# A change to a kernel

A Trainium2 kernel in raw Bass. Each change is traced through the code before it is run; then its result is given, and at the end why.

## The inputs

The reference program's inputs, by name, type and shape:

~~~text
x: float32 [3125, 64]
src: int32 [53125]
dst: int32 [53125]
edge_attr_16: float32 [53125, 16]
L0_gnn_W1: float32 [64, 64]
L0_gnn_b1: float32 [64]
L0_gnn_W2: float32 [64, 64]
L0_gnn_b2: float32 [64]
L0_gnn_gamma: float32 [64]
L0_gnn_beta: float32 [64]
L1_gnn_W1: float32 [64, 256]
L1_gnn_b1: float32 [256]
L1_gnn_W2: float32 [256, 256]
L1_gnn_b2: float32 [256]
L1_gnn_W3: float32 [256, 64]
L1_gnn_b3: float32 [64]
L2_gnn_enc_W: float32 [64, 64]
L2_gnn_enc_b: float32 [64]
L2_gnn_msg_W1: float32 [3, 144, 64]
L2_gnn_msg_b1: float32 [3, 64]
L2_gnn_msg_W2: float32 [3, 64, 64]
L2_gnn_msg_b2: float32 [3, 64]
L2_gnn_gru_Wih: float32 [3, 64, 192]
L2_gnn_gru_Whh: float32 [3, 64, 192]
L2_gnn_gru_bih: float32 [3, 192]
L2_gnn_gru_bhh: float32 [3, 192]
L2_gnn_ro_W1: float32 [64, 64]
L2_gnn_ro_b1: float32 [64]
L2_gnn_ro_W2: float32 [64, 64]
L2_gnn_ro_b2: float32 [64]
L3_gnn_W1: float32 [64, 64]
L3_gnn_a_src1: float32 [64]
L3_gnn_a_dst1: float32 [64]
L3_gnn_b1: float32 [64]
L3_gnn_W2: float32 [64, 64]
L3_gnn_a_src2: float32 [64]
L3_gnn_a_dst2: float32 [64]
L3_gnn_b2: float32 [64]
~~~

## The kernel

This version passes the check below. Parts that the changes do not touch are left out, as marked.

~~~python
from contextlib import ExitStack
import concourse.bass as bass
from concourse import mybir
F32 = mybir.dt.float32
I32 = mybir.dt.int32
I16 = mybir.dt.int16
BF16 = mybir.dt.bfloat16
F8 = mybir.dt.float8e4
F8_WIDE = mybir.dt.float8e5
ALU = mybir.AluOpType
ACT = mybir.ActivationFunctionType
AX = mybir.AxisListType
P = 128
N, E, D = 3125, 53125, 64
NT = -(-N // P)
NP = NT * P
COLS, GROUPS = 8, 4
SPAN = COLS * GROUPS
L = -(-E // P)
L = -(-L // SPAN) * SPAN
EP = P * L
NG = L // COLS
TRIPS = L // SPAN
RING, QRING, ERING = 8, 4, 4
W = D + 1
WG = D + 2
WX = D + 3
HID = 256
EF = 16
CH = 512
NC = -(-NP // CH)
# ... lines 32 to 34 left out
NLAYER = 3
# ... lines 36 to 38 left out
NORM = [("std", "A"), ("norm", "V")]
PHASES = {
# ... lines 41 to 58 stand in the diff
    names = [name for name, _ in PHASES[phase]]
    return [(names[k], step - k) for step in range(NC + len(names) - 1) for k in reversed(range(len(names)))
            if 0 <= step - k < NC]
ORDER = [item for phase in PHASES for item in wave(phase)]
WHO = {name: who for stages in PHASES.values() for name, who in stages}
FILLED_AT, DONE_AT, _count = {}, {}, {"A": 0, "V": 0, "P": 0}
for _name, _c in ORDER:
# ... lines 66 to 73 stand in the diff
        self.banks = -(-self.u // 2)
    def mine(self, q):
# ... lines 76 to 93 left out
TILES = [range(0, 7), range(7, 13), range(13, 19), range(19, NT)]
HOT = (3, 3, 3, 3)
KEPT = (4, 3, 3, 3)
FIRST_FED = 1
TAKEN = [list(reversed(tiles)) for tiles in TILES]
FIRST_TILE, LAST_TILE = TAKEN[0][0], TAKEN[-1][-1]
KEPT_TILES = [t for q, n in enumerate(KEPT) for t in TILES[q][:n]]
PASSES = ([Pass(0, HOT, lent=(2, 2, 1, 1)), Pass(1, HOT, fed=KEPT)]
# ... lines 102 to 109 left out
for _k in range(len(PASSES)):
    for _g in range(NG):
        _s = (_k * NG + _g) % RING
# ... lines 113 to 118 stand in the diff
EIGHTH = L * EF // 8
COUNT_FROM, COUNT_TRIPS = 4, 6
# ... lines 121 to 127 left out
def tiles(c):
    return range(c * CH // P, min(NT, (c + 1) * CH // P))
def cols(c):
    return slice(c * CH, min(NP, (c + 1) * CH))
class Chain:
    def __init__(self, eng, sem):
        self.eng, self.sem, self.n = eng, sem, 0
    def link(self, ins):
        ins.then_inc(self.sem, 1)
        self.n += 1
        self.eng.wait_ge(self.sem, self.n)
    def mark(self, ins):
        ins.then_inc(self.sem, 1)
        self.n += 1
        return self.n
def build(nc, a, out):
    with ExitStack() as ctx:
        ctx.enter_context(nc.allow_non_contiguous_dma(reason="a few columns of one value per partition"))
        def sb(name, shape, dt=F32):
            return ctx.enter_context(nc.sbuf_tensor(name, shape, dt))
        def sem(name):
            return ctx.enter_context(nc.semaphore(name))
        def dram(name, shape, dt=F32):
            return nc.dram_tensor(name, shape, dt, kind="Internal").ap()
        tab = [dram(f"tab{k}", (NP, WG if k >= 5 else D)) for k in range(7)]
# ... lines 153 to 159 stand in the diff
        kept = [dram(f"kept{q}", (TRIPS * P, KEPT[q] * sum(HOT) * P), F8) for q in range(len(TILES))]
        ef_mix = dram("ef_mix", (len(COMBOS) * EF, L * P), BF16)
        hot_src = [dram(f"hot_src{n}", (TRIPS, sum(hot) * P), I16) for n, hot in enumerate(HOT_SETS)]
        big = sb("big", [P, 8 * NP])
        PLACE = {0: 0, 2: 1, 3: 2, 4: 3, 5: 4, 7: 5, 6: 6, 1: 7}
        FM = [big[:, PLACE[k] * NP:(PLACE[k] + 1) * NP] for k in range(8)]
        spans = sb("spans", [P, NP])
        src_i = sb("src_i", [P, L], I32)
        dst_f = sb("dst_f", [P, L + 1])
# ... lines 169 to 175 stand in the diff
        gN = nodes[:, NT * W:].rearrange("p (t d) -> p t d", t=NT)
        ringG = sb("ringG", [P, RING, COLS * WG])
        cold_max = COLS - min(HOT)
        edge_side = sb("edge_side", [P, QRING * COLS * D + ERING * cold_max * P // 2])
# ... lines 180 to 187 left out
        opener = sb("opener", [P, 256 + 3 * WG], BF16)
        q_row = sb("q_row", [P, NLAYER, D])
        ad_row = sb("ad_row", [P, 2, 2])
# ... lines 191 to 193 left out
        node_f = sb("node_f", [P, NT])
        edge_row = sb("edge_row", [P, NT])
        count = sb("count", [P, NT])
        first = sb("first", [P, NT])
        nxt = sb("nxt", [P, NT])
        has = sb("has", [P, NT])
        no_edge = sb("no_edge", [P, NT])
        deg = sb("deg", [P, NT])
        tmp = sb("tmp", [P, NT])
# ... lines 203 to 217 left out
        adN = sb("adN", [P, NT, 2])
# ... lines 219 to 222 left out
        alpha = sb("alpha", [P, COLS])
# ... lines 224 to 230 left out
        bn = sb("bn", [D, 8])
# ... lines 232 to 245 left out
        w_e_parts = sb("w_e_parts", [P, 3, NLAYER * D], BF16)
        w_e_mix = sb("w_e_mix", [P, NLAYER * D], BF16)
        node_minus = sb("node_minus", [P, NT])
# ... lines 249 to 257 left out
        gwx = sb("gwx", [D, 2, WX])
        g_a = sb("g_a", [D, 2, 3])
        g_b0, g_b1 = sb("g_b0", [D, 1]), sb("g_b1", [P, D])
        def split_of(way):
            return FM[7].bitcast(BF16)[:, 0:NT * 3 * way.width].rearrange("p (t j) -> p t j", t=NT)
# ... lines 263 to 267 left out
        HOTS = [kept_tiles[:, KEPT_TILES.index(t) * SIZE:(KEPT_TILES.index(t) + 1) * SIZE] if t in KEPT_TILES else
                last_hot[:] if t == NT - 1 else other_tiles[:, other.index(t) * SIZE:(other.index(t) + 1) * SIZE]
                for t in range(NT)]
        def first_tiles(q):
            at = KEPT_TILES.index(TILES[q][0])
# ... lines 273 to 276 left out
        def rest_of(way):
            home = edge_side[:]
            return home[:, 0:NT * way.width].rearrange("p (t d) -> p t d", d=way.width)
        ef_raw = [edge_side[:, n * EIGHTH:(n + 1) * EIGHTH] for n in range(2)]
# ... lines 281 to 287 stand in the diff
        consts_made = sem("consts_made")
        zero_made, zeros_out = sem("zero_made"), sem("zeros_out")
# ... lines 290 to 292 left out
        pens_ready, pens_turned = sem("pens_ready"), sem("pens_turned")
        lasts_ready, lasts_turned = sem("lasts_ready"), sem("lasts_turned")
        filled, done_a, done_v = sem("filled"), sem("done_a"), sem("done_v")
        vchain = sem("vchain")
        split_ready = sem("split_ready")
        src_hot_in = [sem(f"src_hot_in{s}") for s in range(2)]
        hot_ready, hot_used = sem("hot_ready"), sem("hot_used")
        hot_kept, hot_fed = ([sem(f"{name}{q}") for q in range(len(TILES))] for name in ("hot_kept", "hot_fed"))
        gap_made, lent_ready = sem("gap_made"), sem("lent_ready")
# ... lines 302 to 312 left out
        gap_ready, weighted = sem("gap_ready"), sem("weighted")
# ... lines 314 to 321 stand in the diff
        bn_scale_ready, bn_done = sem("bn_scale_ready"), sem("bn_done")
# ... lines 323 to 327 left out
        def done(name, c):
            return (done_a if WHO[name] == "A" else done_v), DONE_AT[name, c]
        src_d, dst_d, x_d, ef_d = a["src"], a["dst"], a["x"], a["edge_attr_16"]
        FILL = lambda name, c: (filled, FILLED_AT[name, c])
        STATE = FM[1][D:P]
# ... lines 333 to 339 stand in the diff
            return slice(0, BESIDE.start if 2 <= k < 5 and t == NT - 1 else P)
        def chunk_of(table, c):
            return table.rearrange("(t p) d -> p t d", p=P)[:, tiles(c).start:tiles(c).stop]
        def chunk(x, c, width=D):
# ... lines 344 to 353 left out
            return ef_mix[k * EF:(k + 1) * EF].rearrange("f (h x) -> (f h) x", h=8)
# ... lines 355 to 361 stand in the diff
            (w01[:], a["L0_gnn_W1"]), (w02[:], a["L0_gnn_W2"]),
# ... lines 363 to 400 left out
        def _(sp):
# ... lines 402 to 414 stand in the diff
                    sp.wait_ge(hot_ready, len(TILES) * (m - 1))
# ... lines 416 to 420 left out
            def load_edges(l, g):
                if g >= ERING:
                    sp.wait_ge(edge_product, l * NG + g - ERING + 1)
# ... lines 424 to 506 left out
            def load_first():
                sp.wait_ge(first_out, 32)
                sp.dma_start(nxt[:], first_d[1:NP + 1].rearrange("(t p) o -> p (t o)", p=P)).then_inc(first_in, 16)
                row = first_d.rearrange("n o -> (n o)")
# ... lines 511 to 534 left out
            for l in range(NLAYER):
# ... lines 536 to 538 left out
                for c in range(NC):
                    sp.wait_ge(*done(f"pq{l}", c))
                    sp.dma_start(chunk_of(tab[2 + l], c), chunk(pq, c)).then_inc(table_out, 16)
                    sp.dma_start(chunk_of(qtab[l], c), chunk(pq, c, 2 * D)[:, :, D:]).then_inc(qtable_out, 16)
                load_hot_edges(l, 0)
                if l == 0:
                    sp.wait_ge(*FILL("enc", NC - 1))
                feed_unit(2 + l, 0)
                sp.wait_ge(q_scattered, 16 * NT * (l + 1))
                sp.wait_ge(split_ready, 3 + l)
# ... lines 549 to 554 left out
            for l in range(2):
                next_sources(5 + l)
                for c in range(NC):
                    sp.wait_ge(*done(f"gh{l}", c))
# ... lines 559 to 566 stand in the diff
            full = N // P
            for c in range(NC):
                sp.wait_ge(normed, c + 1)
                t = range(tiles(c).start, min(tiles(c).stop, full))
                if len(t):
                    sp.dma_start(out[t.start * P:t.stop * P].rearrange("(t p) d -> p t d", p=P),
                                 yN[:, t.start:t.stop, 0:D]).then_inc(out_done, 16)
            sp.dma_start(out[full * P:N], yN[0:N - full * P, full, 0:D]).then_inc(out_done, 16)
            sp.wait_ge(out_done, 16 * (-(-full * P // CH) + 1))
        @block.gpsimd
        def _(pool):
            def made(ins, n):
                ins.then_inc(consts_made, 1)
# ... lines 580 to 583 left out
            def scatter(table, index, in_ap):
                return pool.indirect_dma_start(out=table, out_offset=bass.IndirectOffsetOnAxis(ap=index, axis=0),
                                               in_=in_ap, in_offset=None, bounds_check=EP - 1, oob_is_err=False)
            def gather_group(k, g):
                way, s, j = PASSES[k], slot_of(k, g), g % GROUPS
                table = x_d if k == 0 else tab[k][:, :]
# ... lines 590 to 596 left out
            def gather_pass(k):
                if k:
                    pool.wait_ge(table_out, 16 * NC * k)
                for g in range(NG):
                    gather_group(k, g)
            def gather_sums(k):
                for s in range(RING):
                    pool.wait_ge(slot_open[s], 16 * ((k + 1) * NG // RING + (s < (k + 1) * NG % RING)))
                source, width = (sums, D) if k < 5 else (sums_w, WG)
                for c in range(NC):
                    for t in tiles(c):
                        gather(gN[:, t, 0:width], source[:, :], end_i[:, t:t + 1]).then_inc(sums_in[c], 16)
# ... lines 609 to 612 left out
            made(pool.iota(node_i[:], pattern=[[P, NT]], base=0, channel_multiplier=1), 4)
            made(pool.iota(tail_i[:], pattern=[[1, 2]], base=L - 1, channel_multiplier=L), 5)
            made(pool.iota(row_i[:], pattern=[[1, 1]], base=0, channel_multiplier=1), 6)
# ... lines 616 to 622 stand in the diff
            gather_sums(1)
            for l in range(NLAYER):
                for c in range(NC):
                    pool.wait_ge(*done(f"pq{l}", c))
                    for t in tiles(c):
                        scatter(q_at_start[:, :], start_i[:, t:t + 1], pq[:, t, D:]).then_inc(q_scattered, 16)
                pool.wait_ge(qtable_out, 16 * NC * (l + 1))
                gather(q_row[:, l, :], qtab[l][:, :], dst_first[:]).then_inc(q_row_in, 16)
# ... lines 631 to 642 stand in the diff
                gather_sums(5 + l)
        @block.scalar
        def _(act):
            def evict(k, i, banks=None):
# ... lines 647 to 650 left out
                if i == 0 and 2 <= k < 5 and banks.start == 0:
                    act.wait_ge(q_scattered, 16 * NT * (k - 1))
                    act.wait_ge(qtable_out, 16 * NC * (k - 1))
                    act.wait_ge(table_out, 16 * NC * k)
# ... lines 655 to 661 left out
            def make_lent(k, i, q):
                way, m = PASSES[k], k * TRIPS + i
# ... lines 664 to 672 stand in the diff
                    act.wait_ge(hot_used, (len(TILES) - 1) * (m - 1) + q + 1)
                else:
# ... lines 675 to 683 left out
                for t in way.theirs(q):
# ... lines 685 to 687 left out
                    ins = nc.scalar.activation(HOTS[t][r], gap_of(t)[r], ACT.Relu, bias=ones[r, 0:1], scale=-1.0,
                                               **narrow(t))
                ins.then_inc(lent_ready, 1)
# ... lines 691 to 695 left out
            def weigh(l, g):
# ... lines 697 to 699 left out
                rows = rows_of(5 + l, g).rearrange("p (u d) -> p u d", d=WG)
                at = g * COLS + 1
# ... lines 702 to 732 left out
            def run_wave(phase, work):
                for name, c in wave(phase):
                    if WHO[name] == "A":
                        if is_filled(name):
                            act.wait_ge(*FILL(name, c))
                        work[name](c, cols(c)).then_inc(done_a, 1)
# ... lines 739 to 745 left out
            def std(prev):
                def go(c, n):
                    act.wait_ge(*done(prev, c))
                    t = tiles(c)
                    return deviation(rstd[:, t.start:t.stop], stat[:, t.start:t.stop])
# ... lines 751 to 762 left out
            for n in range(len(HOT_SETS)):
# ... lines 764 to 770 stand in the diff
            act.wait_ge(weights_in, 16 * len(weight_loads))
# ... lines 772 to 788 left out
            nc.scalar.activation(bn[:, 3:4], bn[:, 1:2], ACT.Sqrt, bias=eps[0:D]).then_inc(bn_done, 1)
# ... lines 790 to 816 left out
            for l in range(2):
# ... lines 818 to 820 left out
                def node_weights(c, n, l=l):
# ... lines 822 to 825 left out
                    for j, x in enumerate(t):
                        ins = nc.scalar.activation(before_part[:, x, :], ps[:, c, j * P:j * P + W], ACT.Copy,
                                                   scale=gap3[:, x, 1:2])
                    return ins
                run_wave(f"gat{l}", {
                    f"gexp{l}": node_weights,
                    "gT1": lambda c, n: drain(FM[0][0:D, n], bank(c), ACT.Relu, g_b0[:]), "gh1": attention_table})
# ... lines 833 to 835 left out
        def _(v):
# ... lines 837 to 842 left out
            def banked(c, width=D):
                return ps[:, c, :].rearrange("p (t d) -> p t d", d=P)[:, 0:len(tiles(c)), 0:width]
            def run_wave(phase, work):
                for name, c in wave(phase):
# ... lines 847 to 864 stand in the diff
                    v.wait_ge(src_hot_in[m % 2], 16 * (m // 2 + 1))
                if k == 0 and i:
                    v.wait_ge(hot_kept[q], 16 * i)
                if i == 0:
                    if q == 0 and k:
                        v.wait_ge(bank_done, BANKS_BEFORE[k])
                    if q == 0 and k == 2:
                        v.wait_ge(*FILL("enc", NC - 1))
# ... lines 873 to 876 left out
            def make_tile(k, i, q, x):
                way, m = PASSES[k], k * TRIPS + i
                if x < len(way.mine(q)):
                    t = way.mine(q)[x]
                    r = rows_made(k, t)
                    ins = v.tensor_scalar(HOTS[t][r], src_hot[m % 2][r], node_f[r, t:t + 1], None, ALU.is_equal,
# ... lines 883 to 912 left out
            def pooled_trip(k, i, beside=None):
                take_products(k, i)
                ahead = i + 2 if i + 2 < TRIPS else None
                for j in range(GROUPS):
                    g = i * GROUPS + j
                    s = slot_of(k, g)
                    rows = rows_of(k, g)
                    v.wait_ge(gathered[s], 16 * GATHERED[k * NG + g])
                    for u in range(COLS):
# ... lines 922 to 926 left out
                        ins = running(k, g, u, rows, before_of(k, g))
# ... lines 928 to 938 left out
            def message_trip(l, i):
# ... lines 940 to 942 left out
                for j in range(GROUPS):
                    g = i * GROUPS + j
                    s = slot_of(k, g)
                    rows, q = rows_of(k, g), ringQ[:, g % QRING, :]
# ... lines 947 to 958 left out
                    for x in range(COLS + AHEAD):
# ... lines 960 to 972 left out
                        ins = running(k, g, u, rows, before_of(k, g))
                        if u < COLS - 1:
                            row_done = chain.mark(ins)
                        else:
                            ins.then_inc(summed, 1)
                        if ahead is not None:
                            make_tile(k, ahead, j, x)
                    v.wait_ge(summed, k * NG + g + 1)
                    if after is not None:
                        v.wait_ge(vchain, q_done)
            def attend_trip(l, i):
# ... lines 984 to 986 left out
                for j in range(GROUPS):
                    g = i * GROUPS + j
                    s, c = slot_of(k, g), slice(g * COLS, (g + 1) * COLS)
                    top_now = running_max[:, g * COLS + 1:(g + 1) * COLS + 1]
# ... lines 991 to 997 stand in the diff
                    link(v.tensor_tensor(both[:, 0], running_max[:, c], pen[:, c], ALU.add))
                    v.tensor_tensor(both, both, top_now.unsqueeze(1).to_broadcast([P, 2, COLS]), ALU.subtract
# ... lines 1000 to 1005 left out
                    for u in range(COLS):
                        v.wait_ge(weighted, (l * NG + g) * (COLS + 2) + u + 3)
                        if u:
                            v.wait_ge(vchain, row_done)
                        elif g:
                            v.wait_ge(summed, k * NG + g)
                        ins = v.scalar_tensor_tensor(rows[:, u, 1:WG], before, expo[:, g % 2, 0, u:u + 1],
# ... lines 1013 to 1029 left out
            def norm(prefix, dst):
                def go(c):
                    t = tiles(c)
                    v.wait_ge(*done(prefix + "_std", c))
                    r = rstd[:, t.start:t.stop]
                    link(v.reciprocal(r, r))
                    return v.tensor_tensor(chunk(dst, c), chunk(yN, c), wide(r), ALU.mult)
                return go
            def back(name):
                def go(c):
                    v.wait_ge(*FILL(name, c))
                    link(v.tensor_tensor(chunk(yN, c), chunk(xN, c), banked(c), ALU.add))
                    return spread(c)
                return go
            def node_sums(name, k, extra):
                def go(c):
                    v.wait_ge(sums_in[c], 16 * len(tiles(c)) * (k + 1))
                    v.wait_ge(*FILL(name, c))
                    link(v.tensor_tensor(chunk(yN, c), chunk(gN, c), banked(c), ALU.add))
                    return extra(c)
# ... lines 1050 to 1052 left out
            def message_table(l):
                def go(c):
                    v.wait_ge(*FILL(f"pq{l}", c))
                    return v.tensor_tensor(chunk(pq, c, P), banked(c, P), b_pq[:, l, :].unsqueeze(1).to_broadcast(
                        [P, len(tiles(c)), P]), ALU.add)
                return go
            v.memset(zeros, 0.0).then_inc(zero_made, 1)
# ... lines 1060 to 1070 left out
            link(v.memset(ro1[D:P, D:W], 0.0))
            link(v.memset(c_ro[D:W, :], 1.0))
            v.wait_ge(consts_made, 7)
            link(v.tensor_copy(node_f[:], node_i[:]))
            link(v.tensor_scalar(node_minus[:], node_f[:], -1.0, None, ALU.mult))
            v.wait_ge(x_in, 16)
            split_table(0, xN[:])
            make_unit(0, 0)
            v.wait_ge(edges_in, 6 * 16)
            link(v.tensor_copy(dst_f[:, 0:L - 14], dst_i))
# ... lines 1081 to 1086 left out
            link(v.tensor_tensor(same[:, 1:L], dst_f[:, 1:L], dst_f[:, 0:L - 1], ALU.is_equal))
            make_unit(0, 1)
# ... lines 1089 to 1094 stand in the diff
            link(v.tensor_scalar(tmp[:, 0:1], beside[:, 1:2], 0.0, BIG, ALU.is_lt, ALU.mult))
            link(v.tensor_tensor(below[:, 1:2], beside[:, 1:2], tmp[:, 0:1], ALU.add))
# ... lines 1097 to 1099 left out
            v.tensor_tensor(spans[:], spans[:], FM[1], ALU.subtract).then_inc(rows_ready, 1)
# ... lines 1101 to 1106 left out
            v.tensor_scalar(flag[:, 4:5], flag[:, 3:4], BIG, -BIG, ALU.mult, ALU.add).then_inc(pens_ready, 1)
            def count_row(t):
# ... lines 1109 to 1111 left out
                v.tensor_copy(edge_row[:, t:t + 1], ps[:, 6 + t % 2, L:L + 1]).then_inc(rows_used, 1)
# ... lines 1113 to 1137 left out
            v.tensor_tensor(w_e_parts[:, 2], w_e, w_e_parts[:, 1], ALU.subtract).then_inc(w_e_split, 1)
# ... lines 1139 to 1145 left out
            link(v.tensor_scalar(tmp[:], tmp[:], float(EP), None, ALU.add))
            link(v.tensor_copy(end_i[:], tmp[:]))
# ... lines 1148 to 1153 stand in the diff
            pooled_trip(0, 12)
            def chunk_stats(c):
                mean_out(chunk(xN, c))
                v.wait_ge(*done("l0_w2", c))
# ... lines 1158 to 1167 left out
            v.tensor_tensor(bn[:, 7:8], c0[:, 3:4], bn[:, 6:7], ALU.subtract).then_inc(bn_scale_ready, 1)
# ... lines 1169 to 1172 left out
            for i in range(TRIPS):
                pooled_trip(1, i)
                if i < 8:
# ... lines 1176 to 1180 left out
                    link(v.tensor_tensor(raw, raw, ef_parts[:, 0], ALU.subtract))
                    link(v.tensor_copy(ef_parts[:, 1], raw))
# ... lines 1183 to 1191 stand in the diff
                for u in range(COLS):
# ... lines 1193 to 1198 left out
                v.tensor_copy(gN[:, :, D], deg[:]).then_inc(deg_ready, 1)
                def cell(c, l=l):
                    v.wait_ge(*FILL(f"cell{l}", c))
                    v.wait_ge(*done(f"rz{l}", c))
# ... lines 1203 to 1207 left out
                def state(c, l=l):
                    v.wait_ge(*done(f"tanh{l}", c))
                    n = cols(c)
                    h, x = STATE[:, n], FM[5][D:P, n]
                    link(v.tensor_tensor(h, h, x, ALU.subtract))
# ... lines 1213 to 1227 stand in the diff
                v.sem_inc(maxima_ready, 1)
                own, beside_it, itself = (three[:, :, x] for x in range(3))
# ... lines 1230 to 1245 left out
                v.tensor_copy(tails[:, W + 1:W + 2], last_of[:]).then_inc(tails_ready, 1)
# ... lines 1247 to 1251 left out
                def node_maxima(c, k=k, own=own):
                    v.wait_ge(sums_in[c], 16 * len(tiles(c)) * (k + 1))
# ... lines 1254 to 1257 left out
                def attend(c, l=l):
                    v.wait_ge(*done(f"gexp{l}", c))
                    t = slice(tiles(c).start, tiles(c).stop)
                    y, rows = chunk(yN, c), gN[:, t, 1:WG]
# ... lines 1262 to 1267 left out
                    if l == 0:
                        link(v.memset(gN[:, t, W:WG], 1.0))
                        return v.tensor_tensor(y, y, wide(tmp[:, t]), ALU.mult)
# ... lines 1271 to 1277 stand in the diff
            for c in range(NC):
                t = tiles(c)
                v.tensor_tensor(chunk(yN, c), chunk(yN, c), wide(rstd[:, t.start:t.stop]), ALU.mult).then_inc(normed, 1)
        @block.tensor
        def _(pe):
            pe.wait_ge(consts_made, 7)
# ... lines 1284 to 1293 stand in the diff
                    for j, t in enumerate(tiles(c)):
                        mm = pe.matmul(ps[:, c, j * P:j * P + width], spans[:, t * P:(t + 1) * P], tails,
                                       start=True, stop=True)
                    return mm
                return go
            def turn(source, width=D):
                def go(c):
                    for j, t in enumerate(tiles(c)):
                        mm = pe.transpose(ps[0:width, c, j * P:(j + 1) * P], source[:, t, 0:width], ident[:])
                    return mm
                return go
            def gathered_turned(l):
                def go(c):
                    n = cols(c)
                    pe.wait_ge(sums_in[c], 16 * len(tiles(c)) * (3 + l))
                    pe.matmul(ps[0:W, c, 0:n.stop - n.start], last_row_wide(2 + l), spans[:, n], start=True, stop=False)
                    for j, t in enumerate(tiles(c)):
                        mm = pe.matmul(ps[0:W, c, j * P:(j + 1) * P], gN[:, t, 0:W], ident[:], start=False,
                                       stop=(t == tiles(c).stop - 1))
                    return mm
# ... lines 1314 to 1323 left out
            def product(pairs, rows=D):
                def go(c):
                    n = cols(c)
                    for q, (wt, x) in enumerate(pairs):
                        mm = pe.matmul(ps[0:rows, c, 0:n.stop - n.start], wt, x[:, n], start=(q == 0),
                                       stop=(q == len(pairs) - 1))
                    return mm
                return go
            def node_product(x, wt, width):
                def go(c):
                    for j, t in enumerate(tiles(c)):
                        mm = pe.matmul(ps[:, c, j * P:j * P + width], x[:, t * P:(t + 1) * P], wt, start=True,
# ... lines 1336 to 1341 stand in the diff
                pe.wait_ge(hot_ready, at(len(TILES), k * TRIPS * len(TILES) + q + 1))
                if way.fed[q]:
                    pe.wait_ge(hot_fed[q], at(16, (k - FIRST_FED) * TRIPS * 16 + 16))
                if way.lent[q]:
                    pe.wait_ge(lent_ready, at(len(TILES), LENT_BEFORE[k] * TRIPS * len(TILES) + q + 1))
                if 2 <= k < 5 and q == len(TILES) - 1:
                    loads = 16 * len(way.places())
                    pe.wait_ge(hot_ef_in, at(loads, ((k - 2) * TRIPS + 1) * loads))
                by_bank = q in (0, len(TILES) - 1)
                banks = [range(b, b + 1) for b in range(way.banks)] if by_bank else [range(way.banks)]
                for some in banks:
                    for t in TAKEN[q]:
                        for u in range(2 * some.start, min(way.u, 2 * some.stop)):
# ... lines 1355 to 1357 left out
                            if opens and not first:
                                pe.wait_ge(evicted, at(way.banks, OPEN + BANKS_BEFORE[k] - way.banks + b + 1))
# ... lines 1360 to 1424 left out
            at = 3 * D
# ... lines 1426 to 1439 left out
            pe.wait_ge(summed, 2 * NG)
# ... lines 1441 to 1446 left out
            for c in range(NC):
                pe.wait_ge(*done("pq0", c))
            run_wave("enc", {"enc": product([(enc_w[:], FM[0][0:D])], P)})
            pe.wait_ge(*done("enc", NC - 1))
            for l in range(NLAYER):
                pe.wait_ge(split_ready, 3 + l)
# ... lines 1453 to 1455 left out
                pe.wait_ge(summed, (3 + l) * NG)
                pe.wait_ge(deg_ready, l + 1)
# ... lines 1458 to 1464 stand in the diff
            for l in range(2):
                k = 5 + l
                pe.wait_ge(split_ready, k + 1)
# ... lines 1468 to 1471 left out
                pe.transpose(ps[0:1, 7, 0:P], running_max[:, L:L + 1], ident[:]).then_inc(maxima_turned, 1)
                pe.wait_ge(carries_ready, l + 1)
                pe.transpose(ps[:, 7, 0:1], car_row[:, 1, :], ones[0:1, :]).then_inc(carries_turned, 1)
                pe.wait_ge(tails_ready, l + 1)
# ... lines 1476 to 1482 stand in the diff
    import concourse.bacc as bacc
# ... lines 1484 to 1503 left out
~~~

## The check

Each version is built for the chip and then run in the instruction-level simulator with its race detector on. The run must end, and the outputs must be finite and agree with the reference within bounds. A version can fail by a data race, a semaphore race, a deadlock, NaN or inf, wrong values, a read of memory that it has not written, or a refusal by the build. The simulator fills memory that was never written with NaN and refuses most reads of bytes that still belong to an earlier tile.

## Change 1, to the kernel above

~~~diff
--- before.py
+++ after.py
@@ -41,18 +41,19 @@
     "gin0": [("l0_carry", "V"), ("l0_T", "A"), ("l0_w1", "A"), ("l0_w2", "A"), ("l0_stats", "V")],
     "gin0_end": [("l0_bn", "A"), ("l0_back", "V")] + [("l0_" + n, w) for n, w in NORM],
     "gin1": [("l1_carry", "V"), ("l1_T", "A"), ("l1_w1a", "A"), ("l1_w1b", "A"), ("l1_w2a", "A"), ("l1_w2b", "A"),
-             ("l1_back", "V")] + [("l1_" + n, w) for n, w in NORM] + [("l2_T", "A"), ("pq0", "V")],
+             ("l1_back", "V")] + [("l1_" + n, w) for n, w in NORM] + [("l2_T", "A"), ("pq0", "V"), ("split2", "V")],
     "enc": [("enc", "A")],
 }
 for _l in range(NLAYER):
     PHASES[f"gru{_l}"] = [(f"T{_l}", "A"), (f"agg{_l}", "A"), (f"rz{_l}", "A"),
                           (f"cell{_l}", "V"), (f"tanh{_l}", "A"), (f"state{_l}", "V")]
-    PHASES[f"gru{_l}"] += ([(f"pq{_l + 1}", "V")] if _l < NLAYER - 1 else
+    PHASES[f"gru{_l}"] += ([(f"pq{_l + 1}", "V"), (f"split{3 + _l}", "V")] if _l < NLAYER - 1 else
                            [("ro1", "A"), ("l2_back", "V")] + [("l2_" + n, w) for n, w in NORM]
-                           + [("gT0", "A"), ("gh0", "A")])
-PHASES["gat0"] = [("gtop0", "V"), ("gexp0", "A"), ("gmix0", "V"), ("gT1", "A"), ("gh1", "A")]
+                           + [("gT0", "A"), ("gh0", "A"), ("split5", "V"), ("at_start0", "V"), ("to_start0", "P")])
+PHASES["gat0"] = [("gtop0", "V"), ("gexp0", "A"), ("gmix0", "V"), ("gT1", "A"), ("gh1", "A"),
+                  ("split6", "V"), ("at_start1", "V"), ("to_start1", "P")]
 PHASES["gat1"] = [("gtop1", "V"), ("gexp1", "A"), ("gmix1", "V")]
-UNFILLED = ("std", "norm", "tanh", "state", "gtop", "gmix", "gexp", "stats", "bn")
+UNFILLED = ("std", "norm", "tanh", "state", "gtop", "gmix", "gexp", "stats", "bn", "split", "start")
 def is_filled(name):
     return not any(u in name for u in UNFILLED)
 def wave(phase):
@@ -66,8 +67,9 @@
     if is_filled(_name):
         _count["P"] += 1
         FILLED_AT[_name, _c] = _count["P"]
-    _count[WHO[_name]] += 1
-    DONE_AT[_name, _c] = _count[WHO[_name]]
+    if WHO[_name] != "P":
+        _count[WHO[_name]] += 1
+        DONE_AT[_name, _c] = _count[WHO[_name]]
 class Pass:
     def __init__(self, k, hot, width=D, fed=(0, 0, 0, 0), lent=(0, 0, 0, 0)):
         self.k, self.hot, self.width, self.u, self.fed, self.lent = k, hot, width, sum(hot), fed, lent
@@ -113,6 +115,7 @@
         _seen[_s] += PASSES[_k].cold(_g % GROUPS)
         GATHERED.append(_seen[_s])
 AHEAD = 3
+STARTS = 5
 EBANK = 6
 COMBOS = [(0, 0), (1, 0), (2, 0), (0, 1), (1, 1), (2, 1), (0, 2), (1, 2)]
 BESIDE = slice(64, 64 + 3 * EF)
@@ -153,7 +156,6 @@
         qtab = [dram(f"qtab{l}", (NP, D)) for l in range(NLAYER)]
         adtab = [dram(f"adtab{l}", (NP, 2)) for l in range(2)]
         q_at_start = dram("q_at_start", (EP, D))
-        ad_at_start = dram("ad_at_start", (EP, 2))
         sums = dram("sums", (EP + 1, D))
         sums_w = dram("sums_w", (EP + 1, WG))
         first_d = dram("first_d", (NP + 1, 1))
@@ -169,7 +171,8 @@
         same = sb("same", [P, L])
         pen = sb("pen", [P, L])
         running_max = sb("running_max", [P, L + 1])
-        ad_e = sb("ad_e", [P, L, 2])
+        ad_e = sb("ad_e", [P, L])
+        steps = sb("steps", [P, L])
         xN = sb("xN", [P, NT, D])
         nodes = sb("nodes", [P, NT * (W + WG)])
         yN = nodes[:, 0:NT * W].rearrange("p (t d) -> p t d", t=NT)
@@ -281,7 +284,7 @@
         ef_parts = ringE.rearrange("p s n -> p (s n)")[:, 0:3 * EIGHTH].rearrange("p (k n) -> p k n", k=3)
         zeros = gN.rearrange("p t d -> p (t d)")[:, 0:2 * L]
         dst_i = gN.rearrange("p t d -> p (t d)")[:, 2 * L:3 * L - 14].bitcast(I32)
-        dst_tail = ad_e[:].rearrange("p l o -> p (l o)")[:, 0:14].bitcast(I32)
+        dst_tail = ad_e[:, 0:14].bitcast(I32)
         ps = ctx.enter_context(nc.psum_tensor("ps", [P, 8, 512], F32))
         src_in, edges_in, x_in, weights_in = sem("src_in"), sem("edges_in"), sem("x_in"), sem("weights_in")
         hot_src_in, hot_src_made, hot_src_out = sem("hot_src_in"), sem("hot_src_made"), sem("hot_src_out")
@@ -314,8 +317,7 @@
         sums_in = [sem(f"sums_in{c}") for c in range(NC)]
         table_out, qtable_out = sem("table_out"), sem("qtable_out")
         q_scattered, q_row_in = sem("q_scattered"), sem("q_row_in")
-        adtab_out, ad_scattered = sem("adtab_out"), sem("ad_scattered")
-        ad_row_in, ad_in = sem("ad_row_in"), sem("ad_in")
+        adtab_out, ad_row_in, start_placed = sem("adtab_out"), sem("ad_row_in"), sem("start_placed")
         maxima_ready, maxima_turned = sem("maxima_ready"), sem("maxima_turned")
         carries_ready, carries_turned = sem("carries_ready"), sem("carries_turned")
         tail_gap, tail_scale, tails_ready = sem("tail_gap"), sem("tail_scale"), sem("tails_ready")
@@ -333,7 +335,10 @@
         pq = FM[6].rearrange("p (t d) -> p t d", t=NT)
         turned = FM[2][:, 0:3 * D]
         enc_wide = FM[2][:, 3 * D:3 * D + P]
-        before_part = FM[7][:, 0:NT * W].rearrange("p (t d) -> p t d", d=W)
+        before_part = edge_side[:, NT * WG:NT * (W + WG)].rearrange("p (t d) -> p t d", d=W)
+        def start_tile(t):
+            at = t % STARTS * (P + L)
+            return FM[6][:, at:at + P], FM[6][:, at + P:at + P + L]
         def narrow(t):
             return {"saturate": False} if t in KEPT_TILES else {}
         def rows_made(k, t):
@@ -355,7 +360,6 @@
         sums_g = sums[0:EP].rearrange("(p l) d -> p (l d)", p=P)
         sums_wg = sums_w[0:EP].rearrange("(p l) d -> p (l d)", p=P)
         q_g = q_at_start.rearrange("(p l) d -> p (l d)", p=P)
-        ad_g = ad_at_start.rearrange("(p l) d -> p (l d)", p=P)
         wih, whh = (a[f"L2_gnn_gru_W{n}"].rearrange("l k n -> k l n") for n in ("ih", "hh"))
         bih, bhh = (a[f"L2_gnn_gru_b{n}"].rearrange("l (g d) -> d l g", g=3) for n in ("ih", "hh"))
         weight_loads = [
@@ -402,13 +406,13 @@
             sp.dma_start(src_i[:], src_d).then_inc(src_in, 16)
             for n in range(len(HOT_SETS)):
                 sp.dma_start(hot_stage[n], a[f"hot_src{n}"]).then_inc(hot_src_in, 16)
+            sp.dma_start(xN[:], x_d.rearrange("(t p) d -> p t d", p=P)).then_inc(x_in, 16)
             sp.dma_start(dst_i, dst_d[:, 0:L - 14]).then_inc(edges_in, 16)
             sp.dma_start(dst_tail, dst_d[:, L - 14:L]).then_inc(edges_in, 16)
             sp.dma_start(beside_i[1:P, 0:1], dst_d[0:P - 1, L - 1:L]).then_inc(edges_in, 16)
             sp.dma_start(beside_i[0:P - 1, 1:2], dst_d[1:P, 0:1]).then_inc(edges_in, 16)
             sp.dma_start(beside_i[0:1, 0:1], a["none"]).then_inc(edges_in, 16)
             sp.dma_start(beside_i[P - 1:P, 1:2], a["none"]).then_inc(edges_in, 16)
-            sp.dma_start(xN[:], x_d.rearrange("(t p) d -> p t d", p=P)).then_inc(x_in, 16)
             def load_sources(k, i):
                 m, way = k * TRIPS + i, PASSES[k]
                 if m >= 2:
@@ -559,8 +563,6 @@
                     sp.dma_start(chunk_of(tab[5 + l], c), chunk(gN, c, WG)).then_inc(table_out, 16)
                     sp.dma_start(chunk_of(adtab[l], c), chunk(adN, c, 2)).then_inc(adtab_out, 16)
                 feed_unit(5 + l, 0)
-                sp.wait_ge(ad_scattered, 16 * NT * (l + 1))
-                sp.dma_start(ad_e[:].rearrange("p l o -> p (l o)"), ad_g).then_inc(ad_in, 16)
                 feed_unit(5 + l, 1)
                 for i in range(TRIPS):
                     trip(5 + l, i)
@@ -616,7 +618,7 @@
             made(pool.iota(FM[1].bitcast(I32), pattern=[[1, NP]], base=0, channel_multiplier=0), 7)
             pool.wait_ge(src_in, 16)
             gather_pass(0)
-            pool.wait_ge(zeros_out, 16 * (NG + 3))
+            pool.wait_ge(zeros_out, 16 * (NG + 2))
             pool.wait_ge(prep_done, 1)
             gather_sums(0)
             gather_pass(1)
@@ -631,12 +633,6 @@
                 gather_pass(2 + l)
                 gather_sums(2 + l)
             for l in range(2):
-                if l:
-                    pool.wait_ge(ad_in, 16 * l)
-                for c in range(NC):
-                    pool.wait_ge(*done(f"gh{l}", c))
-                    for t in tiles(c):
-                        scatter(ad_at_start[:, :], start_i[:, t:t + 1], adN[:, t, :]).then_inc(ad_scattered, 16)
                 pool.wait_ge(adtab_out, 16 * NC * (l + 1))
                 gather(ad_row[:, l, :], adtab[l][:, :], dst_first[:]).then_inc(ad_row_in, 16)
                 gather_pass(5 + l)
@@ -664,9 +660,7 @@
                 if q == 0:
                     act.wait_ge(src_hot_in[m % 2], 16 * (m // 2 + 1))
                 if i == 0:
-                    if q == 0 and k == 0:
-                        act.wait_ge(split_ready, 1)
-                    elif q == 0:
+                    if q == 0 and k:
                         act.wait_ge(bank_done, BANKS_BEFORE[k])
                         act.wait_ge(*done(f"pq{k - 2}", NC - 1))
                 elif q < len(TILES) - 1:
@@ -764,7 +758,6 @@
                 act.dma_start(hot_src[n].rearrange("i e -> (i e)").rearrange("(p x) -> p x", p=P), hot_stage_h[n]
                               ).then_inc(hot_src_out, 16)
             act.wait_ge(zero_made, 1)
-            act.dma_start(ad_g, zeros).then_inc(zeros_out, 16)
             act.dma_start(sums[EP:EP + 1, :], zeros[0:1, 0:D]).then_inc(zeros_out, 16)
             act.dma_start(sums_w[EP:EP + 1, :], zeros[0:1, 0:WG]).then_inc(zeros_out, 16)
             act_pass(0)
@@ -847,18 +840,41 @@
                     if WHO[name] == "V":
                         work[name](c).then_inc(done_v, 1)
                         v.wait_ge(*done(name, c))
-            def split_table(k, table):
+            def split_rows(k, table, t):
                 way = PASSES[k]
-                w, split, rest = way.width, split_of(way), rest_of(way)
+                w, split, rest = way.width, split_of(way)[:, t], rest_of(way)[:, t]
                 link(v.tensor_copy(split[:, :, 0:w], table))
                 link(v.tensor_tensor(rest, table, split[:, :, 0:w], ALU.subtract))
                 link(v.tensor_copy(split[:, :, w:2 * w], rest))
-                link(v.tensor_tensor(split[:, :, 2 * w:], rest, split[:, :, w:2 * w], ALU.subtract))
-                if 2 <= k < 5:
-                    link(v.tensor_copy(split[BESIDE, NT - 1, :].rearrange("r (x d) -> r x d", x=3),
-                                       w_e_parts[BESIDE, :, (k - 2) * D:(k - 1) * D]))
-                v.tensor_copy(opener[:, 0:3 * w], split[:, FIRST_TILE]).then_inc(split_ready, 1)
+                ins = v.tensor_tensor(split[:, :, 2 * w:], rest, split[:, :, w:2 * w], ALU.subtract)
+                if 2 <= k < 5 and t.stop == NT:
+                    link(ins)
+                    ins = v.tensor_copy(split_of(way)[BESIDE, NT - 1, :].rearrange("r (x d) -> r x d", x=3),
+                                        w_e_parts[BESIDE, :, (k - 2) * D:(k - 1) * D])
+                return ins
+            def opened(k):
+                v.tensor_copy(opener[:, 0:3 * PASSES[k].width], split_of(PASSES[k])[:, FIRST_TILE]).then_inc(split_ready, 1)
                 v.wait_ge(split_ready, k + 1)
+            def split_table(k, table):
+                link(split_rows(k, table, slice(0, NT)))
+                opened(k)
+            def split_chunk(k, table, made=None):
+                def go(c):
+                    if made:
+                        v.wait_ge(*done(made, c))
+                    t = slice(tiles(c).start, tiles(c).stop)
+                    return split_rows(k, table[:, t], t)
+                return go
+            def at_start(l):
+                def go(c):
+                    for t in tiles(c):
+                        if l * NT + t >= STARTS:
+                            v.wait_ge(start_placed, l * NT + t - STARTS + 1)
+                        row, column = start_tile(t)
+                        v.tensor_scalar(row, steps[:, 0:P], edge_row[:, t:t + 1], None, ALU.is_equal)
+                        ins = v.tensor_scalar(column, steps[:], count[:, t:t + 1], adN[:, t, 0:1], ALU.is_equal, ALU.mult)
+                    return ins
+                return go
             def start_piece(k, i, q):
                 way, m = PASSES[k], k * TRIPS + i
                 if q == 0:
@@ -991,7 +1007,7 @@
                     rows = rows_of(k, g).rearrange("p (u d) -> p u d", d=WG)
                     both = pair[:, g % 2]
                     v.wait_ge(gathered[s], 16 * GATHERED[k * NG + g])
-                    link(v.tensor_tensor(alpha[:], rows[:, :, 0], ad_e[:, c, 0], ALU.add))
+                    link(v.tensor_tensor(alpha[:], rows[:, :, 0], ad_e[:, c], ALU.add))
                     link(leaky(both[:, 1], alpha[:]))
                     link(v.tensor_tensor_scan(top_now, pen[:, c], both[:, 1], running_max[:, g * COLS:g * COLS + 1],
                                               ALU.add, ALU.max))
@@ -1089,6 +1105,7 @@
             pooled_trip(0, 0)
             link(v.tensor_scalar(pen[:], same[:], BIG, -BIG, ALU.mult, ALU.add))
             link(v.tensor_copy(FM[6], FM[1].bitcast(I32)))
+            link(v.tensor_copy(steps[:], FM[6][:, 0:L]))
             pooled_trip(0, 1)
             link(v.tensor_copy(below[:, 0:1], dst_f[:, 0:1]))
             link(v.memset(below[0:1, 0:1], -1.0))
@@ -1148,6 +1165,11 @@
             link(v.tensor_scalar(tmp[:], has[:], float(-SKIP), float(SKIP), ALU.mult, ALU.add))
             link(v.tensor_tensor(tmp[:], tmp[:], first[:], ALU.add))
             link(v.tensor_copy(start_i[:], tmp[:]))
+            link(v.tensor_scalar(tmp[:], count[:], float(L), None, ALU.is_equal))
+            link(v.tensor_tensor(edge_row[:], edge_row[:], tmp[:], ALU.add))
+            link(v.scalar_tensor_tensor(count[:], tmp[:], float(-L), count[:], ALU.mult, ALU.add))
+            link(v.scalar_tensor_tensor(count[:], count[:], 1.0, has[:], ALU.add, ALU.mult))
+            link(v.tensor_scalar(count[:], count[:], -1.0, None, ALU.add))
             pooled_trip(0, 11)
             link(v.tensor_scalar(FM[1], FM[1], tail[:, 0:1], None, ALU.is_le))
             v.scalar_tensor_tensor(spans[:], FM[6], tail[:, 1:2], FM[1], ALU.is_gt, ALU.mult).then_inc(prep_done, 1)
@@ -1183,9 +1205,10 @@
                     v.tensor_tensor(ef_parts[:, 2], raw, ef_parts[:, 1], ALU.subtract).then_inc(ef_split, 1)
             v.wait_ge(table_out, 16 * NC)
             run_wave("gin1", {"l1_carry": node_sums("l1_carry", 1, add_x), "l1_back": back("l1_back"),
-                              "l1_norm": norm("l1", xN), "pq0": message_table(0)})
+                              "l1_norm": norm("l1", xN), "pq0": message_table(0),
+                              "split2": split_chunk(2, pq[:, :, 0:D])})
             for l in range(NLAYER):
-                split_table(2 + l, pq[:, :, 0:D])
+                opened(2 + l)
                 make_unit(2 + l, 0)
                 v.wait_ge(q_row_in, 16 * (l + 1))
                 v.wait_ge(q_in[0], 16 * (l * (NG // QRING) + 1))
@@ -1213,15 +1236,16 @@
                     link(v.tensor_tensor(h, h, FM[4][D:P, n], ALU.mult))
                     return v.tensor_tensor(h, h, x, ALU.add)
                 run_wave(f"gru{l}", {f"cell{l}": cell, f"state{l}": state, f"pq{l + 1}": message_table(l + 1),
+                                     f"split{3 + l}": split_chunk(3 + l, pq[:, :, 0:D]) if l < NLAYER - 1 else
+                                     split_chunk(5, gN, "gh0"), "at_start0": at_start(0),
                                      "l2_back": back("l2_back"), "l2_norm": norm("l2", xN)})
             for l in range(2):
                 k = 5 + l
-                v.wait_ge(*done(f"gh{l}", NC - 1))
-                split_table(k, gN)
+                opened(k)
                 make_unit(k, 0)
-                v.wait_ge(ad_in, 16 * (l + 1))
+                v.wait_ge(start_placed, NT * (l + 1))
                 v.wait_ge(ad_row_in, 16 * (l + 1))
-                link(v.tensor_tensor_scan(ad_e[:, :, 0], same[:], ad_e[:, :, 0], ad_row[:, l, 0:1], ALU.mult, ALU.add))
+                link(v.tensor_tensor_scan(ad_e[:], same[:], ps[:, 7, 0:L], ad_row[:, l, 0:1], ALU.mult, ALU.add))
                 make_unit(k, 1)
                 for i in range(TRIPS):
                     attend_trip(l, i)
@@ -1271,7 +1295,8 @@
                     link(v.tensor_tensor(y, y, wide(tmp[:, t]), ALU.mult))
                     link(add_x(c))
                     return spread(c)
-                run_wave(f"gat{l}", {f"gtop{l}": node_maxima, f"gmix{l}": attend})
+                run_wave(f"gat{l}", {f"gtop{l}": node_maxima, f"gmix{l}": attend,
+                                     "split6": split_chunk(6, gN, "gh1"), "at_start1": at_start(1)})
             v.sem_inc(spread_ready, 1)
             v.wait_ge(spread_done, 1)
             link(v.reciprocal(rstd[:], rstd[:]))
@@ -1284,10 +1309,12 @@
             def run_wave(phase, work):
                 names = [name for name, _ in PHASES[phase]]
                 for name, c in wave(phase):
-                    if is_filled(name):
-                        k = names.index(name)
-                        if k:
-                            pe.wait_ge(*done(names[k - 1], c))
+                    k = names.index(name)
+                    if k and (is_filled(name) or WHO[name] == "P"):
+                        pe.wait_ge(*done(names[k - 1], c))
+                    if WHO[name] == "P":
+                        work[name](c)
+                    elif is_filled(name):
                         work[name](c).then_inc(filled, 1)
             def carries(tails, width=D):
                 def go(c):
@@ -1336,6 +1363,10 @@
                                        stop=True)
                     return mm
                 return go
+            def to_start(c):
+                for t in tiles(c):
+                    row, column = start_tile(t)
+                    pe.matmul(ps[:, 7, 0:L], row, column, start=(t == 0), stop=(t == NT - 1)).then_inc(start_placed, 1)
             def fetch_piece(k, at, q, first):
                 way = PASSES[k]
                 split, n = split_of(way), 3 * PASSES[k].width
@@ -1458,7 +1489,7 @@
                 work = {f"T{l}": gathered_turned(l), f"agg{l}": product([(w_m2[:, l, :], FM[0][0:W])]),
                         f"rz{l}": product([(w_rz[:, l, :], FM[1])], P), f"cell{l}": product([(w_n[:, l, :], FM[1])], P),
                         "ro1": product([(ro1[D:P], STATE)], W), "l2_back": node_product(FM[2][0:W], ro2[:], D),
-                        "gT0": turn(xN), "gh0": node_product(FM[0][0:D], gwx[:, 0, :], WX)}
+                        "gT0": turn(xN), "gh0": node_product(FM[0][0:D], gwx[:, 0, :], WX), "to_start0": to_start}
                 if l < NLAYER - 1:
                     work[f"pq{l + 1}"] = node_product(STATE, w_pq[D:P, l + 1, :], 2 * D)
                 run_wave(f"gru{l}", work)
@@ -1476,7 +1507,8 @@
                 for c in range(NC):
                     mm = carries(tails[:], W + 2)(c)
                 mm.then_inc(carried, 1)
-                run_wave(f"gat{l}", {"gT1": turn(yN), "gh1": node_product(FM[0][0:D], gwx[:, 1, :], WX)})
+                run_wave(f"gat{l}", {"gT1": turn(yN), "gh1": node_product(FM[0][0:D], gwx[:, 1, :], WX),
+                                     "to_start1": to_start})
 _LAID_OUT = ("x", "src", "dst", "edge_attr_16")
 def kernel(**inputs):
     import numpy as np
~~~

### Trace

1. The hunks in order.
- PHASES gains `split2..split6`, `at_start0/1` on V and `to_start0/1` on P. UNFILLED gains "split" and "start". P items get no DONE_AT.
- `STARTS = 5` is new; `ad_at_start` goes.
- `ad_e` becomes [P, L] and `steps` [P, L] is new.
- `dst_tail` follows `ad_e`. Semaphores `ad_scattered` and `ad_in` go, and `start_placed` comes.
- `before_part` moves from FM[7] to `edge_side`. `start_tile` lies in FM[6].
- SP loads `xN` earlier. The `ad_g` load, the scatters and the zero store go; `zeros_out` goes from NG+3 to NG+2.
- ACT's `make_lent` loses `act.wait_ge(split_ready, 1)`.
- V splits per chunk, builds start tiles, adjusts `edge_row` and `count`, and scans from `ps[:, 7, 0:L]`.
- PE gets `to_start` into bank 7 and a P branch in `run_wave`.

2. Constants: NT = 25, NP = 3200, L = 416, NG = 52, TRIPS = 13, NC = 7. Chunks 0 to 5 hold four tiles each, and chunk 6 holds tile 24. Chunk work uses banks 0 to 6. The new output takes 416 fp32 of bank 7's 512.

3. Do the wave counts hold? "at_start0" and "to_start0" contain "start", and "split3" contains "split", so no fill number is consumed. V items count in done_v in ORDER. PE's P branch waits `done(names[k - 1], c)`, which is `at_start`, a V item with an entry. ACT and V skip P items. Counts agree.

4. Can the start ring lock up? Slots are 544 wide; five take 2720 of 3200. V chunk 0 builds tiles 0 to 3 and increments done_v. Chunk 1 builds tile 4 freely, tile 5 waits `start_placed` 1, and tile 7 waits 3: all chunk 0 tiles, which PE places after done of chunk 0. Chunk 3's tile 15 waits 11 (tile 10, chunk 2), and tile 24 waits 20 (tile 19, chunk 4). For l = 1, tile 0 waits 21, so tile 20, the same slot's last user, is placed. The totals 25 and 50 match `NT * (l + 1)`. Each wait is met by PE work in an earlier position.

5. Is bank 7's accumulation sound? Tile 0 has start=True, the rest False, and every matmul covers all 128 partitions and 416 columns. The Trainium skill's PSUM page says the start flag clears bits over the whole bank, and later writes without it accumulate; no second group is opened in bank 7 inside the wave by a printed line. In gat0 the earlier transposes into bank 7 precede `tails_ready`, which V raises after using them. V's scan reads after 25 placements; the maxima transpose comes behind `maxima_ready`. The scan has one PSUM tensor input, `same` being in SBUF, so it is legal.

6. Who fills the operands? `steps` copies FM[6], the 0..3199 iota, giving 0..415. `adN` is written by `gh`, and `split5`/`split6` wait for it by `made` before `at_start` of that chunk. `count` becomes -1 for a node without an edge, so its column is zero; count = L moves to the next row at column 0. Both pointer scalars are fp32. The values are one start per node that has an edge, with zeros elsewhere, as the scan needs.

7. Is FM[6] free in gru2? It held `pq`. ACT's evict for k = 4 waits `q_scattered` 75 and the table stores before pass 4 proceeds, so readers of `pq` have ended. Uses of FM[6] in omitted lines cannot be judged.

8. `edge_side` holds 2048 + 4*5*64 = 3328 columns. `rest_of` takes 1650 for width 66, and `before_part` 1650 to 3275. They are disjoint and inside. ringQ loads for the next layer still wait `split_ready` 3 + l, raised in `opened` after all chunks. ringE begins at 2048, above rest's 1600. FM[7] no longer has both `before_part` and split6 in gat0.

9. Chunk 6 of split2..4 writes BESIDE over tile 24; `link(ins)` orders it after the previous write. `opened` runs after the wave's last done_v. Closed.

10. Space: `ad_e` loses 416 columns and `steps` gains 416. Stores on `zeros_out` lose one and the wait loses one.

11. The removed block in `make_lent`. Before, with k = 0, i = 0, q = 0, ACT waited `split_ready` 1. V raises this in `split_table(0, xN[:])`, which comes after `link(v.tensor_copy(node_f[:], node_i[:]))` and `link(v.tensor_scalar(node_minus[:], node_f[:], -1.0, ...))`. So that wait carried the node numbers to ACT. Does ACT still learn of them? Pass 0 lends (2, 2, 1, 1) tiles. The printed end is Relu(1 - gap) with bias `ones`; the omitted gap instruction needs the negated node number of tile t, and `node_minus` is the printed table that fits.

12. What remains before the first lent tile: `act.wait_ge(zero_made, 1)` is met by V's first memset, ahead of `node_minus`. `src_hot_in[0]` at 16 comes from an SP load fed by `hot_src_out`, ACT's own store; neither follows V's `node_minus` write. With i = 0 and k = 0 the changed branch issues nothing. `hot_used` is only waited for i > 0. No printed line orders V's `node_minus` write before ACT's read. The gap instruction at 675 to 683 and the setup lines are left out, so a covering wait there cannot be excluded.

13. Is the ordering needed in time? V has to wait for all seven `consts_made`, including the 3200-element iota, before writing `node_minus`. ACT waits for three DMA hops. The values probably land first, so NaN is less likely than a report of unordered accesses.

14. Weighing: the wave, ring, bank 7 and edge_side changes close on their waits. The remaining fault is ACT's first pass-0 lent tile against V's `node_minus` write, which would be met first, early in the run. The forecast is a data race, held with moderate confidence because the reader itself is omitted.

Verdict before the run: it fails with a data race (chance of passing: 42 in 100).

### Result

The version failed with a data race.

~~~text
RaceCondition: Single-core race (core 0)
READ(node_minus) without proper synchronization with prior op WRITE(node_minus) which is DVE instruction #16, but this READ is only synchronized with DVE instructions through #1.
Prior Instruction I-14497 : DVE TensorScalarPtr wait:S[vchain]>=14 out=[dt.float32@node_minus_set:[[25, 128], [1, 25]]] in=[dt.float32@node_f_set:[[25, 128], [1, 25]], -1] op0=AluOpType.mult reverse0=False op1=AluOpType.bypass reverse1=False apply_transpose=False is_tensor_scalar_addr=False is_scalar_tensor_tensor=False is_tensor_tensor_scan=False negate_second_output=False  update:S[vchain]++1
Current Instruction I-9837 : ACT Activation wait:S[src_hot_in0]>=16 out=[dt.float8e5@big_set:[[102400, 128], [1, 1536]]] in=[dt.int16@src_hot0_set:[[1536, 128], [1, 1536]], dt.float32@node_minus_set:[[25, 128], [1, 1]], 1, 0] func=ActivationFunctionType.Abs  update:S[gap_made]++1
~~~

## Trying a fix

Steps 11 and 12 found this. The unordered write, DVE instruction #16, is `node_minus`; the ACT `Abs` behind `src_hot_in0` at 16 reads it, knowing DVE only through #1, the `zero_made` memset. The dropped `split_ready` wait is the fault; restoring it covers every earlier linked constant.

~~~diff
--- before.py
+++ after.py
@@ -661,5 +661,7 @@
                     act.wait_ge(src_hot_in[m % 2], 16 * (m // 2 + 1))
                 if i == 0:
-                    if q == 0 and k:
+                    if q == 0 and k == 0:
+                        act.wait_ge(split_ready, 1)
+                    elif q == 0:
                         act.wait_ge(bank_done, BANKS_BEFORE[k])
                         act.wait_ge(*done(f"pq{k - 2}", NC - 1))
~~~

V raises `split_ready` in `opened(0)`, after the linked write of `node_minus`, so ACT's first lent tile is ordered behind it. No printed step before `opened(0)` needs a lent tile, and the moved `xN` load waits for nothing, so no lockup should follow. No count or space total changes. The risk is a second fault, hidden until now, in the chunked splits: `FM[7]` or `FM[6]` may still serve a left-out reader in `gin1` or `gru2`. Chance of passing: 77 in 100.

The patched version passed the check.

The patched version passed, which confirms that ACT's first lent tile needed an order behind `node_minus`; it was not run on a chip. The restored wait cures the fault but orders more than needed: ACT again waits for the table split, so the overlap that dropping the line allowed is given up. A semaphore of its own, raised right after the linked `node_minus` write, should be enough for the reported read. The rest of the change stays.

## Why change 1 failed

A cross-engine read must be ordered behind the write's completion, in this kernel by a wait on a semaphore such as `split_ready`; the rule follows from the code and the message. Before the change that order came as a side effect of a wait for the split table, which V makes after its linked constants. The Trainium skill's page "Trainium Architecture — The Big Picture" calls unsynced concurrent access to the same memory a real hazard, so a chip could read stale bias values and build wrong tiles. Whether the timing would lose there is not run.

The trace in hindsight. The forecast was right, and by the real cause: steps 11 and 12 decided it. Step 7 is false in "waits `q_scattered` 75": the code waits `16 * NT * (k - 1)`, which is 1200 for k = 4. Steps 11 and 12 guessed at the reader and the `src_hot_in` load in left-out lines; the message settles the reader, an Abs with `node_minus` as bias, and that its wait on `src_hot_in0` ordered no DVE instruction after #1. Step 13's "values probably land first" was a guess that no run on a chip shows. The patched version keeps the wave, start ring and bank 7 accumulation, so its pass bears out their closure, in the simulator alone.

To carry over. When a wait is removed, list every earlier access that it also ordered, not only its named product, and check that each later access that conflicts with one of them is still ordered behind it some other way.
